# A change to a kernel

A Trainium2 kernel in Tile for eight cores. Each change is traced through the code before it is run; then its result is given, and at the end why.

## The inputs

From the reference program:

~~~python
kernel_name = 'mk_hybrid_d1_jaxref_r8_ff60ff'
~~~

The reference program's inputs, by name, type and shape, before any split over the cores:

~~~text
L0_attn_a_x: bfloat16 [8, 256, 256]
L0_attn_a_q_a_w: bfloat16 [192, 256]
L0_attn_a_q_b_w: bfloat16 [2048, 192]
L0_attn_a_kv_a_w: bfloat16 [128, 256]
L0_attn_a_kv_b_w: bfloat16 [3072, 64]
L0_attn_a_o_w: bfloat16 [256, 2048]
L0_attn_b_wq: bfloat16 [256, 16, 128]
L0_attn_b_wk: bfloat16 [256, 16, 128]
L0_attn_b_wv: bfloat16 [256, 16, 128]
L0_attn_b_wo: bfloat16 [16, 128, 256]
L0_ffn_Wg: bfloat16 [8, 256, 256]
L0_ffn_Wu: bfloat16 [8, 256, 256]
L0_ffn_Wd: bfloat16 [8, 256, 256]
L0_ffn_Wr: bfloat16 [256, 8]
L0_ffn_temperature: bfloat16 [1]
~~~

## The kernel

This version passes the check below.

~~~python
from collections import deque
import numpy as np
import ml_dtypes
from concourse import mybir
import concourse.bass as bass
F = mybir.dt.float32
B = mybir.dt.bfloat16
A = mybir.ActivationFunctionType
O = mybir.AluOpType
E = mybir.EngineType
BF = ml_dtypes.bfloat16
CENTER = 1.0 / np.e
LOWER = 0.5 - np.log(4.0 / 3.0)
def input_shard_spec():
    return {"L0_attn_a_x": (("core_a", "core_b", "hbm"), None, None)}
def _consts():
    ident = np.eye(128, dtype=np.float32)
    perm = np.zeros((128, 384), np.float32)
    for j in range(64):
        perm[j, j] = perm[j, 64 + j] = 1.0
        perm[64 + j, 128 + j] = perm[64 + j, 192 + j] = 1.0
    for i in range(32):
        for base in (256, 320):
            perm[64 + 2 * i + 1, base + 2 * i] = -1.0
            perm[64 + 2 * i, base + 2 * i + 1] = 1.0
    t = np.arange(256, dtype=np.float32)[None, :]
    tha = (1.0 / 10000.0 ** (np.arange(0, 64, 2, dtype=np.float32) / 64)).astype(np.float32)
    anga = tha[(np.arange(128) % 64) // 2][:, None] * t
    thb = np.power(np.float32(10000.0), -np.arange(64, dtype=np.float32) / 64)
    angb = thb[np.arange(128) % 64][:, None] * t
    c0 = np.concatenate([ident, perm], 1).astype(BF)
    c1 = np.concatenate([np.cos(anga), np.sin(anga), np.cos(angb), np.sin(angb), -np.sin(angb)], 1).astype(BF)
    return c0, c1
def kernel(tc, ins, outs):
    nc = tc.nc
    V, S, G, T = nc.vector, nc.scalar, nc.gpsimd, nc.tensor
    out = outs[0]
    c0, c1 = _consts()
    c0d = nc.inline_tensor(c0, name="const_perm")
    c1d = nc.inline_tensor(c1, name="const_rope")
    with tc.sbuf_pool(name="wts", bufs=1) as wp, tc.sbuf_pool(name="acts", bufs=1) as ap_, \
            tc.sbuf_pool(name="work", bufs=4) as wk, tc.sbuf_pool(name="work6", bufs=6) as wk6, tc.sbuf_pool(name="work8", bufs=10) as w8, tc.sbuf_pool(name="work2", bufs=2) as w2p, tc.sbuf_pool(name="small", bufs=4) as sm, tc.psum_pool(name="ps", bufs=8) as pp:
        def ps(shape, dt=F):
            return pp.tile(shape, dt, tag="ps", name="ps")
        def bc(ap, n):
            return ap.unsqueeze(1).to_broadcast([128, n, ap.shape[-1]])
        x0 = ap_.tile([128, 2, 256], B, name="x0")
        nc.sync.dma_start(out=x0[:], in_=ins["L0_attn_a_x"][0].rearrange("(t p) e -> p t e", p=128))
        C0 = wp.tile([128, 512], B, name="C0")
        nc.scalar.dma_start(out=C0[:], in_=c0d[:, :])
        kva = wp.tile([128, 256], B, name="kva")
        nc.sync.dma_start(out=kva[:], in_=ins["L0_attn_a_kv_a_w"][:, :])
        qa = wp.tile([96, 2, 256], B, name="qa")
        nc.scalar.dma_start(out=qa[:], in_=ins["L0_attn_a_q_a_w"].rearrange("(t p) e -> p t e", p=96))
        kvb = ins["L0_attn_a_kv_b_w"].rearrange("(h j) c -> j h c", j=192)
        bd = wp.tile([128, 16, 128], B, name="bd")
        nc.scalar.dma_start(out=bd[0:64, :, 0:64], in_=kvb[0:64])
        qb = [wp.tile([128, 4, 192], B, name=f"qb{g}") for g in range(4)]
        qbv = ins["L0_attn_a_q_b_w"].rearrange("(h p) r -> p h r", p=128)
        C1 = wp.tile([128, 5, 256], B, name="C1")
        c1v = c1d[:, :].rearrange("p (a t) -> p a t", a=5)
        for g in range(4):
            nc.sync.dma_start(out=qb[g][:], in_=qbv[:, g * 4:(g + 1) * 4, :])
            if g == 0:
                nc.sync.dma_start(out=C1[:, 0:2, :], in_=c1v[:, 0:2, :])
        ow = [ap_.tile([128, 2048], B, name=f"ow{c}", tag=f"big{c}") for c in range(2)]
        for c in range(2):
            nc.sync.dma_start(out=ow[c][:], in_=ins["L0_attn_a_o_w"].rearrange("(c p) f -> c p f", p=128)[c])
        kvbv = wp.tile([128, 16, 64], B, name="kvbv")
        nc.sync.dma_start(out=kvbv[:], in_=kvb[64:192])
        wr = wp.tile([128, 2, 8], B, name="wr")
        nc.sync.dma_start(out=wr[:], in_=ins["L0_ffn_Wr"].rearrange("(c p) e -> p c e", p=128))
        tmp_t = wp.tile([128, 1], B, name="tmp_t")
        nc.sync.dma_start(out=tmp_t[:], in_=ins["L0_ffn_temperature"][None, :].to_broadcast([128, 1]))
        wg = wp.tile([128, 2, 8, 256], B, name="wg")
        wu = wp.tile([128, 2, 8, 256], B, name="wu")
        wd = wp.tile([128, 2, 8, 256], B, name="wd")
        for e0 in (0, 4):
            for wt, nm in ((wg, "L0_ffn_Wg"), (wu, "L0_ffn_Wu"), (wd, "L0_ffn_Wd")):
                for c in range(2):
                    nc.sync.dma_start(out=wt[:, c, e0:e0 + 4, :],
                                      in_=ins[nm][e0:e0 + 4].rearrange("e (c p) f -> c p e f", p=128)[c])
        nc.sync.dma_start(out=C1[:, 2:5, :], in_=c1v[:, 2:5, :])
        wq = wp.tile([128, 2, 2, 16, 64], B, name="wq")
        wk_ = wp.tile([128, 2, 2, 16, 64], B, name="wk")
        wv = wp.tile([128, 2, 2048], B, name="wv")
        wo = wp.tile([128, 16, 256], B, name="wo")
        for wt, nm in ((wq, "L0_attn_b_wq"), (wk_, "L0_attn_b_wk")):
            src = ins[nm].rearrange("(c p) h (eo d) -> c p eo h d", p=128, eo=2)
            for c in range(2):
                for eo in range(2):
                    nc.sync.dma_start(out=wt[:, c, eo], in_=src[c][:, eo])
        nc.sync.dma_start(out=wv[:], in_=ins["L0_attn_b_wv"].rearrange("(c p) h d -> p c (h d)", p=128))
        nc.sync.dma_start(out=wo[:], in_=ins["L0_attn_b_wo"].rearrange("h p m -> p h m"))
        ident = C0[:, 0:128]
        perm = C0[:, 128:512]
        cosa, sina, cosb = C1[:, 0, :], C1[:, 1, :], C1[:, 2, :]
        sinpm = C1[:, 3:5, :]
        msched = tc.manual_schedule(engines={E.PE, E.Activation, E.DVE, E.Pool})
        msched.__enter__()
        wrm = wp.tile([128, 512], B, name="wrm")
        V.memset(wrm[:], 0.0)
        mhalf = wp.tile([128, 1], F, name="mhalf")
        G.memset(mhalf[:], -0.5)
        G.memset(bd[0:64, :, 64:128], 0.0)
        G.memset(bd[64:128, :, 0:64], 0.0)
        m8c = [wp.tile([128, 8], F, name=f"m8c{i}") for i in range(2)]
        for m in m8c:
            V.memset(m[:], -2.0)
        cbias = wp.tile([128, 1], F, name="cbias")
        V.memset(cbias[:], 0.5 - CENTER)
        dmy = wp.tile([128, 1], F, name="dmy")
        V.memset(dmy[:], 0.0)
        cv = ap_.tile([128, 2, 65], B, name="cv")
        G.memset(cv[:, :, 64:65], 1.0)
        vs = [ap_.tile([128, 16, 129], B, name=f"vs{t}") for t in range(2)]
        for t in range(2):
            G.memset(vs[t][:, :, 128:129], 1.0)
        wr32 = wp.tile([128, 2, 8], F, name="wr32")
        id32 = wp.tile([128, 128], F, name="id32")
        hrtmp = wp.tile([128, 1], F, name="hrtmp")
        def preload(func):
            S.activation(sm.tile([128, 1], F, name="dmo", tag="dmo")[:], dmy[:], func)
        pw_ = ps([128, 512])
        def warm(n):
            for _ in range(n):
                T.matmul(pw_[:], lhsT=wrm[:, 0:128], rhs=wrm[:], start=True, stop=True)
        bg = deque()
        def tick(n=1):
            for _ in range(n):
                if bg:
                    bg.popleft()()
        def flush():
            while bg:
                tick()
        def ln_ops(xt, xn):
            st = sm.tile([128, 6], F, name="st", tag="st")
            mv = sm.tile([128, 2], F, name="mv", tag="mv")
            rs = sm.tile([128, 1], F, name="rs", tag="rs")
            return [
                lambda: V.bn_stats(st[:], xt),
                lambda: V.bn_aggr(mv[:], st[:]),
                lambda: (V.tensor_scalar(rs[:], mv[:, 1:2], 1e-5, None, op0=O.add),
                         G.tensor_tensor(rs[:], rs[:], mhalf[:], op=O.pow)),
                lambda: V.tensor_scalar(xn[:], xt, mv[:, 0:1], rs[:], op0=O.subtract, op1=O.mult),
            ]
        def lnT(xn, xnT, x32=None):
            pt = ps([128, 2, 128], xn.dtype)
            for c in range(2):
                T.transpose(pt[:, c, :], xn[:, c * 128:(c + 1) * 128], ident if x32 is None else id32[:])
            S.copy(xnT, pt[:])
            if x32 is not None:
                V.tensor_copy(x32, pt[:])
        def route_ops(x32, t, wb):
            def tl(nm, n=8):
                return sm.tile([128, n], F, name=nm, tag="r_" + nm)
            th, nd, m1, w0, mx, mr, fb, se = [tl(n) for n in ("th", "nd", "m1", "w0", "mx", "mr", "fb", "se")]
            tt = tl("tt", 16)
            ws, ne, S1 = [tl(n, 1) for n in ("ws", "ne", "S1")]
            w = sm.tile([128, 8], B, name="w", tag="r_w")
            def spread(e0):
                pw = ps([128, 4, 128])
                for j in range(4):
                    T.matmul(pw[:, j, :], lhsT=w[:, e0 + j:e0 + j + 1].to_broadcast([128, 128]), rhs=ident, start=True, stop=True)
                S.copy(wb[:, e0:e0 + 4, :], pw[:])
            def first():
                z = ps([128, 8])
                for c in range(2):
                    T.matmul(z[:], lhsT=x32[:, c, :], rhs=wr32[:, c, :], start=c == 0, stop=c == 1)
                S.activation(th[:], z[:], A.Tanh, scale=hrtmp[:])
            return [
                first,
                lambda: (S.activation(nd[:], th[:], A.Abs, scale=0.5, bias=cbias[:]),
                         V.tensor_scalar(m1[:], th[:], 2.0 * LOWER - 1.0, None, op0=O.is_ge)),
                lambda: (S.activation(tt[:, 0:8], nd[:], A.Tanh, scale=5.0),
                         S.activation(tt[:, 8:16], nd[:], A.Tanh, scale=0.5 / 0.3),
                         V.scalar_tensor_tensor(m1[:], th[:], 0.0, m1[:], op0=O.is_le, op1=O.mult)),
                lambda: V.tensor_scalar(tt[:], tt[:], 1.0, 0.5, op0=O.add, op1=O.mult),
                lambda: V.reciprocal(tt[:], tt[:]),
                lambda: (V.max(mx[:], tt[:, 8:16]),
                         V.scalar_tensor_tensor(w0[:], tt[:, 0:8], 1.0, m1[:], op0=O.subtract, op1=O.mult, accum_out=ws[:])),
                lambda: V.tensor_copy(m8c[t][:, 0:2], mx[:, 0:2]),
                lambda: (V.match_replace(out=mr[:], in_to_replace=m8c[t][:], in_values=tt[:, 8:16], imm_value=1.0),
                         V.tensor_scalar(ne[:], ws[:], 1e-8, None, op0=O.is_lt)),
                lambda: V.tensor_tensor(fb[:], tt[:, 8:16], mr[:], op=O.subtract),
                lambda: V.scalar_tensor_tensor(se[:], fb[:], ne[:], w0[:], op0=O.mult, op1=O.add, accum_out=S1[:]),
                lambda: V.tensor_scalar(S1[:], S1[:], 1e-8, None, op0=O.max),
                lambda: V.reciprocal(S1[:], S1[:]),
                lambda: V.tensor_scalar(w[:], se[:], S1[:], None, op0=O.mult),
            ], (lambda: spread(0), lambda: spread(4))
        def gu(xnT, e, hU, between=lambda: None):
            pg = ps([128, 2, 2, 128])
            for i, wt in enumerate((wg, wu)):
                for f in range(2):
                    for c in range(2):
                        T.matmul(pg[:, i, f, :], lhsT=wt[:, c, e, f * 128:(f + 1) * 128], rhs=xnT[:, c, :], start=c == 0, stop=c == 1)
            between()
            sg = wk6.tile([128, 2, 128], B, name="sg", tag="s1")
            S.activation(sg[:], pg[:, 0], A.Silu)
            between()
            V.tensor_tensor(hU[:], pg[:, 1], sg[:], op=O.mult)
        def weigh(en, hT, hU, wb, e):
            en.tensor_tensor(hT[:], hU[:], bc(wb[:, e, :], 2), op=O.mult)
        def down(po, hT, e):
            for f in range(2):
                T.matmul(po[:], lhsT=hT[:, f, :], rhs=wd[:, f, e, :], start=e == 0 and f == 0, stop=e == 7 and f == 1)
        def ffn_plain(xs, xo):
            for t in range(2):
                xn = w2p.tile([128, 256], F, name="xnp", tag="accP0")
                xnT = wk.tile([128, 2, 128], B, name="xnTp", tag="t1")
                x32 = w2p.tile([128, 2, 128], F, name="x32p", tag="accP1")
                wb = wk.tile([128, 8, 128], B, name="wbp", tag="wbp", bufs=1)
                for op in ln_ops(xs[t][:], xn):
                    op()
                lnT(xn, xnT[:], x32[:])
                ops, sp = route_ops(x32, t, wb)
                for op in (*ops, *sp):
                    op()
                po = ps([128, 256])
                for e in range(8):
                    hT = wk.tile([128, 2, 128], B, name="hTp", tag="t2")
                    gu(xnT, e, hT)
                    weigh(V, hT, hT, wb, e)
                    down(po, hT, e)
                V.tensor_tensor(xo[t][:], po[:], xs[t][:], op=O.add)
        def ffn(xs, xo, first, mid, pool_until):
            N = 16
            xn = [w2p.tile([128, 256], F, name="xn32", tag="xn32") for _ in range(2)]
            xnT = [w2p.tile([128, 2, 128], B, name="xnT", tag="xnTf") for _ in range(2)]
            x32 = [w2p.tile([128, 2, 128], F, name="x32", tag="x32") for _ in range(2)]
            wb = [w2p.tile([128, 8, 128], B, name="wb", tag="wb") for _ in range(2)]
            hU, hT, po = {}, {}, {}
            first(xn[0])
            lnT(xn[0], xnT[0][:], x32[0][:])
            l1 = ln_ops(xs[1][:], xn[1])
            (r0, s0), (r1, s1) = [route_ops(x32[t], t, wb[t]) for t in range(2)]
            bg.extend([l1[0], r0[0], l1[1], l1[2], r0[1], r0[2], l1[3]] + r0[3:])
            todo_w, todo_d = deque(), deque()
            n = 0
            while n < N or todo_w or todo_d:
                if n == 5:
                    lnT(xn[1], xnT[1][:], x32[1][:])
                if n == 7:
                    bg.extend(r1)
                if n == 12:
                    flush()
                    for f in s1:
                        f()
                mid(n)
                if n == 8:
                    for f in s0:
                        f()
                nd = len(todo_d)
                for _ in range(min(2, len(todo_w)) if n >= 9 else 0):
                    m = todo_w.popleft()
                    hT[m] = wk.tile([128, 2, 128], B, name="hT", tag="s3")
                    weigh(G if m % 2 == 0 and m < pool_until else V, hT[m], hU.pop(m), wb[m // 8], m % 8)
                    todo_d.append(m)
                if n < N:
                    hU[n] = w8.tile([128, 2, 128], B, name="hU", tag="s2")
                    todo_w.append(n)
                    gu(xnT[n // 8], n % 8, hU[n], lambda: tick(2))
                    if n == N - 1:
                        preload(A.Exp)
                for _ in range(min(2, nd)):
                    m = todo_d.popleft()
                    t, e = divmod(m, 8)
                    if e == 0:
                        po[t] = ps([128, 256])
                    down(po[t], hT.pop(m), e)
                    if e == 7:
                        V.tensor_tensor(xo[t][:], po[t][:], xs[t][:], op=O.add)
                tick(2)
                n += 1
            flush()
        warm(6)
        xnA = [w2p.tile([128, 256], B, name="xnb", tag="xnb") for t in range(2)]
        la, lb = [ln_ops(x0[:, t, :], xnA[t]) for t in range(2)]
        la[0](); lb[0](); la[1](); lb[1](); la[2](); lb[2]()
        V.tensor_copy(bd[64:128, :, 64:128], ident[64:128, 64:128].unsqueeze(1).to_broadcast([64, 16, 64]))
        la[3](); lb[3]()
        qaT = wp.tile([128, 2, 256], B, name="qaT")
        kw = wp.tile([128, 2, 384], B, name="kw")
        for c in range(2):
            pk = ps([128, 384])
            T.matmul(pk[:], lhsT=kva[:, c * 128:(c + 1) * 128], rhs=perm, start=True, stop=True)
            S.copy(kw[:, c, :], pk[:])
        pt = ps([128, 2, 192], B)
        for c in range(2):
            for t in range(2):
                T.transpose(pt[:, c, t * 96:(t + 1) * 96], qa[:, t, c * 128:(c + 1) * 128], ident[0:96, 0:96])
        S.copy(qaT[:, :, 0:192], pt[:])
        S.copy(qaT[:, :, 192:256], pt[:, :, 128:192])
        warm(2)
        xnTa = ap_.tile([128, 2, 256], B, name="xnTa")
        for t in range(2):
            lnT(xnA[t], xnTa[:, :, t * 128:(t + 1) * 128])
        w2a = [wp.tile([128, 2, 4, 64], B, name=f"w2a{g}") for g in range(4)]
        w2b = [wp.tile([128, 4, 64], B, name=f"w2b{g}") for g in range(4)]
        def w2prep(g):
            pa = ps([128, 4, 2, 64])
            for j in range(4):
                T.matmul(pa[:, j], lhsT=qb[g][:, j, 0:128], rhs=bd[:, 4 * g + j, :], start=True, stop=True)
            pb = ps([128, 4, 64])
            for j in range(4):
                for k in range(2):
                    T.matmul(pb[64 * k:64 * k + 64, j], lhsT=qb[g][:, j, 128:192], rhs=bd[:, 4 * g + j, 64 * k:64 * k + 64], start=True, stop=True)
            S.copy(w2a[g][:].rearrange("p k h d -> p h k d"), pa[:])
            V.tensor_copy(w2b[g][:], pb[:])
        pq = ps([128, 2, 256])
        for m in range(2):
            for c in range(2):
                T.matmul(pq[:, m, :], lhsT=qaT[:, c, m * 128:(m + 1) * 128], rhs=xnTa[:, c, :], start=c == 0, stop=c == 1)
        xq = ap_.tile([128, 2, 256], B, name="xq")
        S.copy(xq[:], pq[:])
        w2prep(0)
        pkk = ps([128, 2, 256])
        pkc = ps([128, 512])
        for m in range(2):
            for c in range(2):
                T.matmul(pkk[:, m, :], lhsT=kw[:, c, (m + 1) * 128:(m + 2) * 128], rhs=xnTa[:, c, :], start=c == 0, stop=c == 1)
        for c in range(2):
            T.matmul(pkc[:, 0:256], lhsT=kw[:, c, 0:128], rhs=xnTa[:, c, :], start=c == 0, stop=c == 1)
        for t in range(2):
            for c in range(2):
                T.matmul(pkc[:, 256 + t * 64:256 + (t + 1) * 64], lhsT=xnTa[:, c, t * 128:(t + 1) * 128], rhs=kw[:, c, 0:64], start=c == 0, stop=c == 1)
        kc = ap_.tile([128, 256], B, name="kc")
        k1 = ap_.tile([128, 256], B, name="k1")
        k2 = ap_.tile([128, 256], B, name="k2")
        kt_ = ap_.tile([128, 4, 256], B, name="kt")
        V.tensor_tensor(kt_[:, 0:2, :], pkk[:], bc(cosa, 2), op=O.mult)
        V.tensor_tensor(kt_[:, 2:4, :], pkk[:], bc(sina, 2), op=O.mult)
        S.copy(kc[:], pkc[:, 0:256])
        S.copy(cv[:, :, 0:64], pkc[:, 256:384].rearrange("p (t c) -> p t c", t=2))
        V.tensor_tensor(k1[:], kt_[:, 0, :], kt_[:, 3, :], op=O.add)
        V.tensor_tensor(k2[:], kt_[:, 2, :], kt_[:, 1, :], op=O.subtract)
        owT = [ap_.tile([128, 8, 256], B, name=f"owT{i}", tag=f"big{2 + i}") for i in range(2)]
        wvo = wp.tile([128, 8, 256], B, name="wvo")
        def prep_owT(g):
            po = ps([128, 4, 256], B)
            for j in range(4):
                h = g * 4 + j
                for c in range(2):
                    T.transpose(po[:, j, c * 128:(c + 1) * 128], ow[c][:, h * 128:(h + 1) * 128], ident)
            S.copy(owT[g // 2][:, (g % 2) * 4:(g % 2) * 4 + 2, :], po[:, 0:2])
            V.tensor_copy(owT[g // 2][:, (g % 2) * 4 + 2:(g % 2) * 4 + 4, :], po[:, 2:4])
        def prep_wvo(g):
            pw = ps([128, 2, 256])
            for j in range(2):
                h = 4 * g + 2 * j
                T.matmul(pw[0:64, j, :], lhsT=kvbv[:, h, :], rhs=owT[h // 8][:, h % 8, :], start=True, stop=True)
                T.matmul(pw[64:128, j, :], lhsT=kvbv[:, h + 1, :], rhs=owT[h // 8][:, h % 8 + 1, :], start=True, stop=True)
            (S.copy if g % 2 else V.tensor_copy)(wvo[:, 2 * g:2 * g + 2, :], pw[:])
        pta, on, oTa, ptb, onb, oTb = [], [], [], [], [], []
        def alloc_a():
            pta[:] = [ap_.tile([128, 2, 256], B, name=f"pta{h}", tag=f"pt{h}") for h in range(16)]
            on[:] = [ap_.tile([128, 16, 64], B, name=f"ona{t}", tag=f"on{t}") for t in range(2)]
            oTa[:] = [ap_.tile([128, 8, 128], B, name=f"oTa{t}", tag=f"oT{t}") for t in range(2)]
        def alloc_b():
            ptb[:] = [ap_.tile([128, 384], B, name=f"ptb{h}", tag=f"pt{h}") for h in range(16)]
            onb[:] = [ap_.tile([128, 16, 128], B, name=f"onb{t}", tag=f"on{t}") for t in range(2)]
            oTb[:] = [ap_.tile([128, 16, 128], B, name=f"oTb{t}", tag=f"oT{t}") for t in range(2)]
        alloc_a()
        recA = ap_.tile([128, 2, 16], F, name="recA")
        qs = {}
        def a_q(g):
            pc, pr = ps([128, 2, 256]), ps([128, 2, 256])
            for j in range(2):
                T.matmul(pc[:, j], lhsT=w2a[g][:, 0, 2 * j:2 * j + 2, :], rhs=xq[:, 0, :], start=j == 0, stop=False)
                T.matmul(pr[:, j], lhsT=w2a[g][:, 1, 2 * j:2 * j + 2, :], rhs=xq[:, 0, :], start=j == 0, stop=False)
            for j in range(2):
                T.matmul(pc[:, j], lhsT=w2b[g][0:64, 2 * j:2 * j + 2, :], rhs=xq[0:64, 1, :], start=False, stop=j == 1)
                T.matmul(pr[:, j], lhsT=w2b[g][64:128, 2 * j:2 * j + 2, :], rhs=xq[64:128, 1, :], start=False, stop=j == 1)
            qc = wk.tile([128, 2, 256], B, name="qc", tag="t1")
            q1 = wk.tile([128, 2, 256], B, name="q1", tag="t2")
            q2 = wk.tile([128, 2, 256], B, name="q2", tag="t3")
            S.copy(qc[:], pc[:])
            V.tensor_tensor(q1[:], pr[:], bc(cosa, 2), op=O.mult)
            V.tensor_tensor(q2[:], pr[:], bc(sina, 2), op=O.mult)
            qs[g] = (qc, q1, q2)
        def a_s(p):
            sc = [ps([128, 2, 256]), ps([128, 2, 256])]
            for k in range(2):
                for n, (kk, qq) in enumerate(zip((kc, k1, k2), qs[p // 2])):
                    for h in range(2):
                        r = slice(64 * h, 64 * h + 64)
                        T.matmul(sc[h][:, k, :], lhsT=kk[r, k * 128:(k + 1) * 128], rhs=qq[r, p % 2, :], start=n == 0, stop=n == 2)
            for h in range(2):
                S.activation(pta[2 * p + h][:], sc[h][:], A.Exp)
        def a_av(t, h0, nh):
            po = ps([128, nh, 65])
            for j in range(nh):
                for k in range(2):
                    T.matmul(po[:, j, :], lhsT=pta[h0 + j][:, k, t * 128:(t + 1) * 128], rhs=cv[:, k, :], start=k == 0, stop=k == 1)
            rc = recA[:, t, h0:h0 + nh]
            V.reciprocal(rc, po[:, :, 64])
            V.tensor_tensor(on[t][:, h0:h0 + nh, :], po[:, :, 0:64], rc.unsqueeze(2).to_broadcast([128, nh, 64]), op=O.mult)
        def a_T(t, p0, np_):
            pt = ps([128, np_, 128], B)
            for j in range(np_):
                p = p0 + j
                T.transpose(pt[:, j, :], on[t][:, 2 * p:2 * p + 2, :], ident)
            S.copy(oTa[t][:, p0:p0 + np_, :], pt[:])
        po_a = {}
        def a_o(t, p0, np_, xin, xo):
            if p0 == 0:
                po_a[t] = ps([128, 256])
            for p in range(p0, p0 + np_):
                T.matmul(po_a[t][:], lhsT=oTa[t][:, p, :], rhs=wvo[:, p, :], start=p == 0, stop=p == 7)
            if p0 + np_ == 8:
                V.tensor_tensor(xo[:], po_a[t][:], xin, op=O.add)
        def xt(nm, dt=F):
            return [ap_.tile([128, 256], dt, name=f"{nm}_{t}") for t in range(2)]
        x1, x2, x3, mine = xt("x1"), xt("x2"), xt("x3"), xt("mine", B)
        a_q(0)
        w2prep(1)
        for p in range(8):
            if p == 1:
                V.tensor_copy(id32[:], ident)
                V.tensor_copy(wr32[:], wr[:])
                V.reciprocal(hrtmp[:], tmp_t[:])
                V.tensor_scalar(hrtmp[:], hrtmp[:], 0.5, None, op0=O.mult)
            if p in (1, 3, 5):
                a_q(p // 2 + 1)
            a_s(p)
            if p in (0, 2):
                w2prep(2 + p // 2)
            if p >= 1:
                a_av(0, 2 * (p - 1), 2)
            if 1 <= p <= 4:
                prep_owT(p - 1)
            if 2 <= p <= 5:
                prep_wvo(p - 2)
            if p in (3, 5, 7):
                a_av(1, 4 * ((p - 3) // 2), 4)
            if p == 5:
                a_T(0, 0, 4)
            if p == 6:
                a_o(0, 0, 4, None, None)
        preload(A.Silu)
        a_av(0, 14, 2)
        a_T(1, 0, 4)
        a_T(0, 4, 4)
        a_o(1, 0, 4, None, None)
        a_o(0, 4, 4, x0[:, 0, :], x1[0])
        def first1(xn):
            ops = ln_ops(x1[0][:], xn)
            ops[0]()
            ops[1]()
            ops[2]()
            a_av(1, 12, 4)
            ops[3]()
            a_T(1, 4, 4)
            a_o(1, 4, 4, x0[:, 1, :], x1[1])
        xnB = [w2p.tile([128, 256], B, name="xnb", tag="xnb") for t in range(2)]
        xnTb = [ap_.tile([128, 2, 128], B, name=f"xnTb{t}") for t in range(2)]
        def mid1(n):
            if n == 14:
                bg.extend(ln_ops(x2[0][:], xnB[0]))
            if n == 17:
                flush()
                lnT(xnB[0], xnTb[0][:])
        ffn(x1, x2, first1, mid1, 14)
        alloc_b()
        recB = ap_.tile([128, 2, 16], F, name="recB")
        qk2 = [ap_.tile([128, 2, 2, 2, 256], B, name=f"qk{i}", tag=f"big{i}") for i in range(4)]
        qk = [qk2[p // 2][:, p % 2] for p in range(8)]
        def b_qk(p, t, pool_add):
            ts = slice(t * 128, (t + 1) * 128)
            pe = ps([128, 2, 2, 128])
            for i, wt in enumerate((wq, wk_)):
                for eo in range(2):
                    for c in range(2):
                        T.matmul(pe[:, i, eo, :], lhsT=wt[:, c, eo, 2 * p:2 * p + 2, :], rhs=xnTb[t][:, c, :], start=c == 0, stop=c == 1)
            qe = wk.tile([128, 4, 128], B, name="qe", tag="t1")
            ca = wk.tile([128, 2, 2, 128], B, name="ca", tag="t2")
            sb_ = wk.tile([128, 2, 2, 128], B, name="sb_", tag="t3")
            S.copy(qe[:], pe[:].rearrange("p a b t -> p (a b) t"))
            def mul():
                V.tensor_tensor(ca[:].rearrange("p a b t -> p (a b) t"), qe[:], bc(cosb[:, ts], 4), op=O.mult)
                V.tensor_tensor(sb_[:], qe[:].rearrange("p (a b) t -> p a b t", a=2), sinpm[:, :, ts].unsqueeze(1).to_broadcast([128, 2, 2, 128]), op=O.mult)
            def add():
                en = G if pool_add else V
                for eo in range(2):
                    en.tensor_tensor(qk[p][:, :, eo, ts], ca[:, :, eo, :], sb_[:, :, 1 - eo, :], op=O.add)
            return mul, add
        def b_v(t, g, eng):
            pv = ps([128, 512])
            for c in range(2):
                T.matmul(pv[:], lhsT=xnTb[t][:, c, :], rhs=wv[:, c, g * 512:(g + 1) * 512], start=c == 0, stop=c == 1)
            (S.copy if eng == "s" else V.tensor_copy)(vs[t][:, 4 * g:4 * g + 4, 0:128], pv[:].rearrange("p (h d) -> p h d", h=4))
        def b_s(p):
            sc = [ps([128, 384]), ps([128, 384])]
            for kt, (oc, qs_) in enumerate(((slice(0, 256), slice(0, 256)), (slice(256, 384), slice(128, 256)))):
                for eo in range(2):
                    for h in range(2):
                        r = slice(64 * h, 64 * h + 64)
                        T.matmul(sc[h][:, oc], lhsT=qk[p][r, 1, eo, kt * 128:(kt + 1) * 128], rhs=qk[p][r, 0, eo, qs_], start=eo == 0, stop=eo == 1)
            for h in range(2):
                pt = ptb[2 * p + h]
                S.activation(pt[:], sc[h][:], A.Exp, scale=1.0 / 128.0)
                dg = pt[:].rearrange("p (a b) -> p a b", b=128)[:, 0:3:2, :]
                G.affine_select(dg, dg, pattern=[[0, 2], [1, 128]], compare_op=O.is_ge, fill=0.0, base=0, channel_multiplier=-1)
        def b_av(t, h0, nh):
            po = ps([128, nh, 129])
            for j in range(nh):
                pt = ptb[h0 + j]
                if t == 0:
                    T.matmul(po[:, j, :], lhsT=pt[:, 0:128], rhs=vs[0][:, h0 + j, :], start=True, stop=True)
                else:
                    T.matmul(po[:, j, :], lhsT=pt[:, 128:256], rhs=vs[0][:, h0 + j, :], start=True, stop=False)
                    T.matmul(po[:, j, :], lhsT=pt[:, 256:384], rhs=vs[1][:, h0 + j, :], start=False, stop=True)
            rc = recB[:, t, h0:h0 + nh]
            V.reciprocal(rc, po[:, :, 128])
            V.tensor_tensor(onb[t][:, h0:h0 + nh, :], po[:, :, 0:128], rc.unsqueeze(2).to_broadcast([128, nh, 128]), op=O.mult)
        def b_T(t, h0, nh):
            pT = ps([128, nh, 128], B)
            for j in range(nh):
                T.transpose(pT[:, j, :], onb[t][:, h0 + j, :], ident)
            S.copy(oTb[t][:, h0:h0 + nh, :], pT[:])
        po_b = {}
        def b_o(t, h0, nh):
            if h0 == 0:
                po_b[t] = ps([128, 256])
            for h in range(h0, h0 + nh):
                T.matmul(po_b[t][:], lhsT=oTb[t][:, h, :], rhs=wo[:, h, :], start=h == 0, stop=h == 15)
            if h0 + nh == 16:
                V.tensor_tensor(x3[t][:], po_b[t][:], x2[t][:], op=O.add)
        bg.extend(ln_ops(x2[1][:], xnB[1]))
        adds = deque()
        def rope(p, t):
            mul, add = b_qk(p, t, p % 2 == 1)
            tick(1)
            mul()
            adds.append(add)
            if len(adds) > 1:
                adds.popleft()()
        for p in range(8):
            rope(p, 0)
            if p % 2 == 1:
                b_v(0, p // 2, "s")
            if p == 6:
                flush()
                lnT(xnB[1], xnTb[1][:])
        av0 = [(0, 3), (3, 3), (6, 3), (9, 3), (12, 3), (15, 1)]
        for p in range(8 + 4):
            if p < 8:
                rope(p, 1)
            if p == 8:
                adds.popleft()()
            if p < 8 and p % 2 == 1:
                b_v(1, p // 2, "v")
            if p in (3, 5, 7, 9):
                b_s(p - 3)
                b_s(p - 2)
            if p in (6, 8, 10):
                for _ in range(2 if p < 10 else 1):
                    b_av(0, *av0.pop(0))
            if p == 10:
                b_T(0, 0, 8)
        preload(A.Silu)
        b_av(1, 0, 3)
        b_av(0, *av0.pop(0))
        b_av(1, 3, 3)
        b_o(0, 0, 8)
        b_T(0, 8, 8)
        b_av(1, 6, 3)
        b_o(0, 8, 8)
        def first2(xn):
            ops = ln_ops(x3[0][:], xn)
            ops[0]()
            ops[1]()
            ops[2]()
            b_av(1, 9, 3)
            b_T(1, 0, 8)
            ops[3]()
            b_av(1, 12, 3)
            b_av(1, 15, 1)
            b_o(1, 0, 8)
            b_T(1, 8, 8)
            b_o(1, 8, 8)
        inr = [wp.tile([128, 32], F, name=f"inr{i}") for i in range(2)]
        cnt = sm.tile([128, 1], F, name="cnt")
        ones = sm.tile([128, 1], F, name="ones")
        V.memset(ones[:], 1.0)
        flag = sm.tile([1, 1], mybir.dt.int32, name="flag")
        def in_range(i, rec):
            r = rec[:].rearrange("p a b -> p (a b)")
            V.tensor_scalar(inr[i][:], r, 1e-20, None, op0=O.is_ge)
            V.scalar_tensor_tensor(inr[i][:], r, 1e20, inr[i][:], op0=O.is_le, op1=O.mult)
        def find_flag():
            in_range(0, recA)
            in_range(1, recB)
            V.tensor_tensor(inr[0][:], inr[0][:], inr[1][:], op=O.add)
            V.tensor_reduce(cnt[:], inr[0][:], axis=mybir.AxisListType.X, op=O.add)
        def find_flag2():
            pf = ps([128, 1])
            T.matmul(pf[0:1, :], lhsT=cnt[:], rhs=ones[:], start=True, stop=True)
            V.tensor_scalar(flag[:], pf[0:1, :], 8191.5, None, op0=O.is_lt)
        def softmax_T(sc, dst, t, scale, causal):
            sf = w2p.tile([128, 256], F, name="sf", tag="es")
            V.tensor_scalar(sf[:], sc, scale, None, op0=O.mult)
            if causal:
                G.affine_select(sf[:], sf[:], pattern=[[-1, 256]], compare_op=O.is_ge, fill=-1e30, base=t * 128, channel_multiplier=1)
            nm = sm.tile([128, 1], F, name="nm", tag="st")
            V.tensor_reduce(nm[:], sf[:], axis=mybir.AxisListType.X, op=O.max)
            V.tensor_scalar(nm[:], nm[:], -1.0, None, op0=O.mult)
            pe = w2p.tile([128, 256], B, name="pe", tag="xnb")
            S.activation(pe[:], sf[:], A.Exp, bias=nm[:])
            for k in range(2):
                if dst(k) is not None:
                    pt = ps([128, 128], B)
                    T.transpose(pt[:], pe[:, k * 128:(k + 1) * 128], ident)
                    V.tensor_copy(dst(k), pt[:])
        def with_max():
            alloc_a()
            for p in range(8):
                if p % 2 == 0:
                    a_q(p // 2)
                for h in range(2):
                    r = slice(64 * h, 64 * h + 64)
                    for t in range(2):
                        ts = slice(t * 128, (t + 1) * 128)
                        sc = ps([128, 256])
                        for n, (kk, qq) in enumerate(zip((kc, k1, k2), qs[p // 2])):
                            T.matmul(sc[:], lhsT=qq[r, p % 2, ts], rhs=kk[r, :], start=n == 0, stop=n == 2)
                        softmax_T(sc[:], lambda k: pta[2 * p + h][:, k, ts], t, 1.0, False)
            for t in range(2):
                for h0 in range(0, 16, 4):
                    a_av(t, h0, 4)
                a_T(t, 0, 4)
                a_T(t, 4, 4)
                a_o(t, 0, 4, None, None)
                a_o(t, 4, 4, x0[:, t, :], x1[t])
            ffn_plain(x1, x2)
            alloc_b()
            xnB = [w2p.tile([128, 256], B, name="xnb", tag="xnb") for t in range(2)]
            for t in range(2):
                for op in ln_ops(x2[t][:], xnB[t]):
                    op()
                lnT(xnB[t], xnTb[t][:])
                for p in range(8):
                    mul, add = b_qk(p, t, False)
                    mul()
                    add()
                for g in range(4):
                    b_v(t, g, "v")
            for h in range(16):
                p, r = h // 2, slice(64 * (h % 2), 64 * (h % 2) + 64)
                for t in range(2):
                    ts = slice(t * 128, (t + 1) * 128)
                    sc = ps([128, 256])
                    for eo in range(2):
                        T.matmul(sc[:], lhsT=qk[p][r, 0, eo, ts], rhs=qk[p][r, 1, eo, :], start=eo == 0, stop=eo == 1)
                    softmax_T(sc[:], lambda k: (ptb[h][:, 0:128] if k == 0 else None) if t == 0 else ptb[h][:, 128 + k * 128:256 + k * 128], t, 1.0 / 128.0, True)
            for t in range(2):
                for h0 in range(0, 15, 3):
                    b_av(t, h0, 3)
                b_av(t, 15, 1)
                b_T(t, 0, 8)
                b_T(t, 8, 8)
                b_o(t, 0, 8)
                b_o(t, 8, 8)
        ffn(x3, mine, first2, lambda n: find_flag() if n == 3 else find_flag2() if n == 9 else None, 8)
        msched.__exit__(None, None, None)
        rv = nc.values_load(flag[0:1, 0:1], engines=[E.PE, E.Activation, E.DVE, E.Pool, E.SP], min_val=0, max_val=1)
        with tc.If(rv != 0, preferred_fallthrough_block=False):
            with tc.For_i(0, 1, iteration_sync="reg_based"):
                with_max()
                ffn_plain(x3, mine)
        every = [ap_.tile([128, 8, 256], B, name=f"every{t}", tag=f"big{t}") for t in range(2)]
        with tc.collective(replica_groups=[list(range(8))], shared_outs=[every[0][:], every[1][:]], sems=2) as cc:
            for t in range(2):
                cc.remote_dma_broadcast_einops(every[t][:], mine[t][:], remote_sem=cc.sems[t], repeat="R p f -> S p R f")
            for t in range(2):
                cc.wait_inc(cc.sems[t], 16, acquire=[every[t][:]])
        for t in range(2):
            nc.sync.dma_start(out=out.rearrange("r (t p) e -> t p r e", p=128)[t], in_=every[t][:])
~~~

## The check

Each version is built for the chip and then run in the instruction-level simulator with its race detector on. The run must end, and the outputs must be finite and agree with the reference within bounds. A version can fail by a data race, a semaphore race, a deadlock, NaN or inf, wrong values, a read of memory that it has not written, or a refusal by the build. The simulator fills memory that was never written with NaN and refuses most reads of bytes that still belong to an earlier tile. Tile gives a tile its slot at its first write; tiles of one tag take their slots in the order in which the code first writes them, while other ready work may be reordered; a deadlock over slots is found when the kernel is built. The race detector takes semaphore waits and drains, with what follows from them, as order. Queue order serves between TensorE's matmuls and transposes, except in the row-tile case below; on another engine it does not order a compute instruction's write after an earlier compute instruction's read, whatever the distance. It also counts as data races, when nothing orders them, two engines on one PSUM bank and 32-partition quadrant, reads included; two matmuls from different row tiles of one tiling mode into one bank and quadrant; and two Pool instructions in which different Q7 cores both read or both write the same 16 partitions, the cores being counted from each operand's start partition. A wait on an engine's compute instruction covers its earlier compute instructions. Most reads of SBUF or PSUM bytes last written under another tensor's name are refused, padding included.

## Change 1, to the kernel above

~~~diff
--- before.py
+++ after.py
@@ -223,7 +223,7 @@
                     weigh(V, hT, hT, wb, e)
                     down(po, hT, e)
                 V.tensor_tensor(xo[t][:], po[:], xs[t][:], op=O.add)
-        def ffn(xs, xo, first, mid, pool_until):
+        def ffn(xs, xo, first, mid, pool_until, l1_at, lnT1_at, z1_at, s0_at, s1_at, after=None):
             N = 16
             xn = [w2p.tile([128, 256], F, name="xn32", tag="xn32") for _ in range(2)]
             xnT = [w2p.tile([128, 2, 128], B, name="xnT", tag="xnTf") for _ in range(2)]
@@ -234,24 +234,26 @@
             lnT(xn[0], xnT[0][:], x32[0][:])
             l1 = ln_ops(xs[1][:], xn[1])
             (r0, s0), (r1, s1) = [route_ops(x32[t], t, wb[t]) for t in range(2)]
-            bg.extend([l1[0], r0[0], l1[1], l1[2], r0[1], r0[2], l1[3]] + r0[3:])
+            bg.extend([l1[0], r0[0], l1[1], l1[2], r0[1], r0[2], l1[3]] + r0[3:] if l1_at == 0 else r0)
             todo_w, todo_d = deque(), deque()
             n = 0
             while n < N or todo_w or todo_d:
-                if n == 5:
+                if n == l1_at and n:
+                    bg.extendleft(l1[::-1])
+                if n == lnT1_at:
                     lnT(xn[1], xnT[1][:], x32[1][:])
-                if n == 7:
+                if n == z1_at:
                     bg.extend(r1)
-                if n == 12:
+                if n == s1_at:
                     flush()
                     for f in s1:
                         f()
                 mid(n)
-                if n == 8:
+                if n == s0_at:
                     for f in s0:
                         f()
                 nd = len(todo_d)
-                for _ in range(min(2, len(todo_w)) if n >= 9 else 0):
+                for _ in range(min(2, len(todo_w)) if n > s0_at else 0):
                     m = todo_w.popleft()
                     hT[m] = wk.tile([128, 2, 128], B, name="hT", tag="s3")
                     weigh(G if m % 2 == 0 and m < pool_until else V, hT[m], hU.pop(m), wb[m // 8], m % 8)
@@ -260,8 +262,8 @@
                     hU[n] = w8.tile([128, 2, 128], B, name="hU", tag="s2")
                     todo_w.append(n)
                     gu(xnT[n // 8], n % 8, hU[n], lambda: tick(2))
-                    if n == N - 1:
-                        preload(A.Exp)
+                    if n == N - 1 and after is not None:
+                        preload(after)
                 for _ in range(min(2, nd)):
                     m = todo_d.popleft()
                     t, e = divmod(m, 8)
@@ -357,7 +359,7 @@
             on[:] = [ap_.tile([128, 16, 64], B, name=f"ona{t}", tag=f"on{t}") for t in range(2)]
             oTa[:] = [ap_.tile([128, 8, 128], B, name=f"oTa{t}", tag=f"oT{t}") for t in range(2)]
         def alloc_b():
-            ptb[:] = [ap_.tile([128, 384], B, name=f"ptb{h}", tag=f"pt{h}") for h in range(16)]
+            ptb[:] = [[ap_.tile([128, 2, 128 * (t + 1)], B, name=f"ptb{t}_{i}", tag=f"pt{8 * t + i}") for i in range(8)] for t in range(2)]
             onb[:] = [ap_.tile([128, 16, 128], B, name=f"onb{t}", tag=f"on{t}") for t in range(2)]
             oTb[:] = [ap_.tile([128, 16, 128], B, name=f"oTb{t}", tag=f"oT{t}") for t in range(2)]
         alloc_a()
@@ -460,7 +462,7 @@
             if n == 17:
                 flush()
                 lnT(xnB[0], xnTb[0][:])
-        ffn(x1, x2, first1, mid1, 14)
+        ffn(x1, x2, first1, mid1, 14, 0, 5, 7, 8, 12, A.Exp)
         alloc_b()
         recB = ap_.tile([128, 2, 16], F, name="recB")
         qk2 = [ap_.tile([128, 2, 2, 2, 256], B, name=f"qk{i}", tag=f"big{i}") for i in range(4)]
@@ -480,39 +482,37 @@
                 V.tensor_tensor(ca[:].rearrange("p a b t -> p (a b) t"), qe[:], bc(cosb[:, ts], 4), op=O.mult)
                 V.tensor_tensor(sb_[:], qe[:].rearrange("p (a b) t -> p a b t", a=2), sinpm[:, :, ts].unsqueeze(1).to_broadcast([128, 2, 2, 128]), op=O.mult)
             def add():
-                en = G if pool_add else V
-                for eo in range(2):
-                    en.tensor_tensor(qk[p][:, :, eo, ts], ca[:, :, eo, :], sb_[:, :, 1 - eo, :], op=O.add)
+                (G if pool_add else V).tensor_tensor(qk[p][:, :, :, ts], ca[:], sb_[:, :, ::-1, :], op=O.add)
             return mul, add
-        def b_v(t, g, eng):
+        def b_v(t, g):
             pv = ps([128, 512])
             for c in range(2):
                 T.matmul(pv[:], lhsT=xnTb[t][:, c, :], rhs=wv[:, c, g * 512:(g + 1) * 512], start=c == 0, stop=c == 1)
-            (S.copy if eng == "s" else V.tensor_copy)(vs[t][:, 4 * g:4 * g + 4, 0:128], pv[:].rearrange("p (h d) -> p h d", h=4))
-        def b_s(p):
-            sc = [ps([128, 384]), ps([128, 384])]
-            for kt, (oc, qs_) in enumerate(((slice(0, 256), slice(0, 256)), (slice(256, 384), slice(128, 256)))):
-                for eo in range(2):
-                    for h in range(2):
-                        r = slice(64 * h, 64 * h + 64)
-                        T.matmul(sc[h][:, oc], lhsT=qk[p][r, 1, eo, kt * 128:(kt + 1) * 128], rhs=qk[p][r, 0, eo, qs_], start=eo == 0, stop=eo == 1)
+            S.copy(vs[t][:, 4 * g:4 * g + 4, 0:128], pv[:].rearrange("p (h d) -> p h d", h=4))
+        def b_pt(t, h, kt):
+            return ptb[t][2 * (h // 4) + h % 2][:, (h % 4) // 2, kt * 128:(kt + 1) * 128]
+        def b_s(t, j):
+            sc = [ps([128, 2, t + 1, 128]) for _ in range(2)]
+            for a in range(2):
+                for kt in range(t + 1):
+                    for eo in range(2):
+                        for h in range(2):
+                            r = slice(64 * h, 64 * h + 64)
+                            T.matmul(sc[h][:, a, kt, :], lhsT=qk[2 * j + a][r, 1, eo, kt * 128:(kt + 1) * 128],
+                                     rhs=qk[2 * j + a][r, 0, eo, t * 128:(t + 1) * 128], start=eo == 0, stop=eo == 1)
             for h in range(2):
-                pt = ptb[2 * p + h]
-                S.activation(pt[:], sc[h][:], A.Exp, scale=1.0 / 128.0)
-                dg = pt[:].rearrange("p (a b) -> p a b", b=128)[:, 0:3:2, :]
+                pt = ptb[t][2 * j + h]
+                S.activation(pt[:], sc[h][:].rearrange("p a k q -> p a (k q)"), A.Exp, scale=1.0 / 128.0)
+                dg = pt[:, :, t * 128:(t + 1) * 128]
                 G.affine_select(dg, dg, pattern=[[0, 2], [1, 128]], compare_op=O.is_ge, fill=0.0, base=0, channel_multiplier=-1)
-        def b_av(t, h0, nh):
-            po = ps([128, nh, 129])
-            for j in range(nh):
-                pt = ptb[h0 + j]
-                if t == 0:
-                    T.matmul(po[:, j, :], lhsT=pt[:, 0:128], rhs=vs[0][:, h0 + j, :], start=True, stop=True)
-                else:
-                    T.matmul(po[:, j, :], lhsT=pt[:, 128:256], rhs=vs[0][:, h0 + j, :], start=True, stop=False)
-                    T.matmul(po[:, j, :], lhsT=pt[:, 256:384], rhs=vs[1][:, h0 + j, :], start=False, stop=True)
-            rc = recB[:, t, h0:h0 + nh]
+        def b_av(t, p):
+            po = ps([128, 2, 129])
+            for i in range(2):
+                for kt in range(t + 1):
+                    T.matmul(po[:, i, :], lhsT=b_pt(t, 2 * p + i, kt), rhs=vs[kt][:, 2 * p + i, :], start=kt == 0, stop=kt == t)
+            rc = recB[:, t, 2 * p:2 * p + 2]
             V.reciprocal(rc, po[:, :, 128])
-            V.tensor_tensor(onb[t][:, h0:h0 + nh, :], po[:, :, 0:128], rc.unsqueeze(2).to_broadcast([128, nh, 128]), op=O.mult)
+            return lambda: V.tensor_tensor(onb[t][:, 2 * p:2 * p + 2, :], po[:, :, 0:128], rc.unsqueeze(2).to_broadcast([128, 2, 128]), op=O.mult)
         def b_T(t, h0, nh):
             pT = ps([128, nh, 128], B)
             for j in range(nh):
@@ -528,57 +528,54 @@
                 V.tensor_tensor(x3[t][:], po_b[t][:], x2[t][:], op=O.add)
         bg.extend(ln_ops(x2[1][:], xnB[1]))
         adds = deque()
-        def rope(p, t):
-            mul, add = b_qk(p, t, p % 2 == 1)
-            tick(1)
-            mul()
-            adds.append(add)
-            if len(adds) > 1:
-                adds.popleft()()
-        for p in range(8):
-            rope(p, 0)
-            if p % 2 == 1:
-                b_v(0, p // 2, "s")
-            if p == 6:
+        def b_step(n):
+            late = []
+            if n == 8:
                 flush()
                 lnT(xnB[1], xnTb[1][:])
-        av0 = [(0, 3), (3, 3), (6, 3), (9, 3), (12, 3), (15, 1)]
-        for p in range(8 + 4):
-            if p < 8:
-                rope(p, 1)
-            if p == 8:
+            for t in range(2):
+                m = n - 8 * t
+                if 3 <= m <= 9 and m % 2 == 1:
+                    b_s(t, (m - 3) // 2)
+            if n < 16:
+                mul, add = b_qk(n % 8, n // 8, n % 2 == 0)
+            for t in range(2):
+                m = n - 8 * t
+                if 4 <= m <= 11:
+                    late.append(b_av(t, m - 4))
+                if 7 <= m <= 13 and m % 2 == 1:
+                    b_T(t, 2 * (m - 7), 4)
+                if 8 <= m <= 14 and m % 2 == 0:
+                    b_o(t, 2 * (m - 8), 4)
+            if n < 16 and n % 2 == 1:
+                b_v(n // 8, (n % 8) // 2)
+            tick(1)
+            if adds:
                 adds.popleft()()
-            if p < 8 and p % 2 == 1:
-                b_v(1, p // 2, "v")
-            if p in (3, 5, 7, 9):
-                b_s(p - 3)
-                b_s(p - 2)
-            if p in (6, 8, 10):
-                for _ in range(2 if p < 10 else 1):
-                    b_av(0, *av0.pop(0))
-            if p == 10:
-                b_T(0, 0, 8)
-        preload(A.Silu)
-        b_av(1, 0, 3)
-        b_av(0, *av0.pop(0))
-        b_av(1, 3, 3)
-        b_o(0, 0, 8)
-        b_T(0, 8, 8)
-        b_av(1, 6, 3)
-        b_o(0, 8, 8)
+            if n < 16:
+                mul()
+                adds.append(add)
+            for f in late:
+                f()
+            tick(1)
+        for n in range(15):
+            b_step(n)
         def first2(xn):
             ops = ln_ops(x3[0][:], xn)
-            ops[0]()
-            ops[1]()
-            ops[2]()
-            b_av(1, 9, 3)
-            b_T(1, 0, 8)
+            for f in ops[:3]:
+                f()
+            b_step(15)
             ops[3]()
-            b_av(1, 12, 3)
-            b_av(1, 15, 1)
-            b_o(1, 0, 8)
-            b_T(1, 8, 8)
-            b_o(1, 8, 8)
+            b_step(16)
+        def mid2(n):
+            if n < 6:
+                b_step(17 + n)
+            if n == 0:
+                preload(A.Silu)
+            if n == 10:
+                find_flag()
+            if n == 13:
+                find_flag2()
         inr = [wp.tile([128, 32], F, name=f"inr{i}") for i in range(2)]
         cnt = sm.tile([128, 1], F, name="cnt")
         ones = sm.tile([128, 1], F, name="ones")
@@ -644,7 +641,7 @@
                     mul()
                     add()
                 for g in range(4):
-                    b_v(t, g, "v")
+                    b_v(t, g)
             for h in range(16):
                 p, r = h // 2, slice(64 * (h % 2), 64 * (h % 2) + 64)
                 for t in range(2):
@@ -652,16 +649,15 @@
                     sc = ps([128, 256])
                     for eo in range(2):
                         T.matmul(sc[:], lhsT=qk[p][r, 0, eo, ts], rhs=qk[p][r, 1, eo, :], start=eo == 0, stop=eo == 1)
-                    softmax_T(sc[:], lambda k: (ptb[h][:, 0:128] if k == 0 else None) if t == 0 else ptb[h][:, 128 + k * 128:256 + k * 128], t, 1.0 / 128.0, True)
-            for t in range(2):
-                for h0 in range(0, 15, 3):
-                    b_av(t, h0, 3)
-                b_av(t, 15, 1)
+                    softmax_T(sc[:], lambda k: b_pt(t, h, k) if k <= t else None, t, 1.0 / 128.0, True)
+            for t in range(2):
+                for p in range(8):
+                    b_av(t, p)()
                 b_T(t, 0, 8)
                 b_T(t, 8, 8)
                 b_o(t, 0, 8)
                 b_o(t, 8, 8)
-        ffn(x3, mine, first2, lambda n: find_flag() if n == 3 else find_flag2() if n == 9 else None, 8)
+        ffn(x3, mine, first2, mid2, 8, 6, 8, 9, 5, 13)
         msched.__exit__(None, None, None)
         rv = nc.values_load(flag[0:1, 0:1], engines=[E.PE, E.Activation, E.DVE, E.Pool, E.SP], min_val=0, max_val=1)
         with tc.If(rv != 0, preferred_fallthrough_block=False):
~~~

### Trace

1. The hunks, in order.
 - `ffn` gains `l1_at, lnT1_at, z1_at, s0_at, s1_at, after`, which replace the constants 5, 7, 8, 12 and the Exp preload. It touches the `bg` order and tags "s2" (10 slots), "s3" (4), "ps" (8 banks).
 - `alloc_b`: `ptb[t][i]` is [128, 2, 128(t+1)] bf16 on tags pt0..pt15.
 - `b_qk.add`: one instruction with `sb_[:, :, ::-1, :]`.
 - `b_v`: always ScalarE. New `b_pt`; `b_s(t, j)` covers head pairs 2j and 2j+1; `b_av(t, p)` returns its multiply.
 - `b_step(n)` for n = 0..22 replaces the loops; `first2` and `mid2` call steps 15 to 22.
 - `with_max` follows the new helpers. The second `ffn` call gets 8, 6, 8, 9, 5, 13.

2. First `ffn` call: 0, 5, 7, 8, 12, Exp. With `l1_at == 0` the conditional spans the whole sum, so the old list is chosen. `n == l1_at and n` is false at 0. `n > s0_at` is n >= 9 as before. This call is unchanged.

3. `b_s` shapes. For t=1, `sc` is [128, 2, 2, 128] fp32 = 2048 bytes, one bank; t=0 takes 1024 bytes. `ptb[1]` is 2·256·2 = 1024 bytes, equal to `pta`'s [128,2,256] bf16; `ptb[0]` is 512. No slot grows.
 - `sc[h][:].rearrange("p a k q -> p a (k q)")` is contiguous and matches `pt` [128,2,128(t+1)].
 - Matmuls alternate h, so rows 0-63 and 64-127 are different row tiles, but `sc[0]` and `sc[1]` are separate tiles in separate banks. Within one bank all four groups use the same row tile.
 - Accumulation: for (a, kt) the pair eo=0 (start), eo=1 (stop) finishes for each h before the next start in that bank. A later start clears bits, not data, as the Trainium skill's PSUM page says, so closed columns survive.

4. Mapping of heads. `b_s(t, j)` writes `ptb[t][2j+h][:, a, ...]` for p = 2j+a, head 2p+h = 4j+2a+h. `b_pt(t, h)` reads `ptb[t][2*(h//4) + h%2][:, (h%4)//2]`: head 4j+2a+h gives 2j+h and a. Column kt·128 matches `(k q)`. They agree.

5. Causal mask. `dg` is the diagonal kt=t, [128, 2, 128], with keys on partitions and queries free; q − partition >= 0 is kept. For t=0 it is the only block; for t=1 block kt=1. Correct.

6. `add`: output `qk[p][:, :, :, ts]` is [128,2,2,128]; `ca` has the same shape; `sb_[:, :, ::-1, :]` swaps eo, matching the old `1 - eo`. Does a negative step make an illegal operand? It lies in dim 2, an element step of −128 beginning at element 128, all inside the tile, and partitions still come from dim 0. The Trainium skill's SBUF page treats later dims as plain element steps and reports a VectorE read backwards. The operand has partition plus three free dims [2,2,128]; `sb_` strides 256, −128, 1, and the output's strides are 512, 256, 1. The previous `mul` already used [128,2,2,128] for `sb_`. A `::-1` slice accepted by the AP class is not shown; nothing printed refuses it. On Pool, each core works on its own partitions; `ca`, `sb_` come from VectorE by semaphore. Closed as far as printed.

7. `b_step` order, t=0. `b_qk(p,0)` is issued at n=p; its `add` is popped at n=p+1. `b_s(0,j)` occurs at n = 2j+3 and needs p=2j, 2j+1. The add of p=2j+1 is appended at n=2j+1 and popped at n=2j+2, before n=2j+3. For j=3, n=9: add of p=7 popped at n=8. Closed.
 For t=1: n=8+p, `b_s(1,j)` at n=11+2j; add for n=15 popped at n=16, before `b_s(1,3)` at n=17. At n=16 `adds` still has one. Keys kt=0 come from t=0. Closed.

8. `b_av(0, p)` at n=p+4 needs j=p//2, issued at 2j+3 <= p+3. Good. V: `b_v(0,g)` at n=2g+1; pair p uses heads 2p, 2p+1, g=p//2, at 2(p//2)+1 < p+4. For t=1, m shifted: `b_v(1,g)` at n=8+2g+1. Closed. `vs[:, :, 128]` ones are set at the start.

9. `b_T(t, 2(m−7), 4)` at m=7,9,11,13: h0 = 0,4,8,12, so pairs h0/2 and h0/2+1 = m−7, m−6. `b_av` of pair m−6 is issued at step m−2, with its multiply run late in that step. Good. `b_o` at m=8,10,12,14: h0 = 0,4,8,12, one step after `b_T`. At m=14, `h0 + nh == 16` writes x3. For t=0 that is n=14; for t=1, n=22.

10. x3 readers. `first2` calls `ops[0]` on `x3[0]` after n=14: written. `x3[1]` is written at n=22, which is `mid2(5)`. `l1` reads `x3[1]` through bn_stats. `l1_at == 6`: `bg.extendleft(l1[::-1])` at loop n=6, after `mid2(5)`. `extendleft` of the reversed list leaves l1[0] first. The `bg` start is `r0`. Order holds.
 `lnT1_at` 8 needs `l1[3]` issued. Each iteration with n<N runs `tick(2)` in both `between` calls plus `tick(2)` at the end: 6 ops. At n=6 the four l1 ops are popped in `gu` and after. So xn[1] is ready by n=8.

11. `b_step` itself calls `tick(1)` twice, in `mid2`. In `first2`, `bg` is empty apart from leftovers: `ln_ops(x2[1])` extended before the loop gives four ops, ticked by n=1, and x2[1] is complete after ffn 1. `flush()` at n=8 then `lnT(xnB[1])`. Closed. Does xnT[1] serve n=8? `lnT` at n=8 precedes `gu` for n=8. Good.

12. r0 timing: 13 ops. n=0: `mid2(0)` ticks 2 then 6: 8; n=1: the rest. `s0` at n=5 needs `w`: done. x32[0] is written by `lnT` before. wr32 fine. `z1_at` 9: r1 extended; x32[1] written at 8. r1's 13 ops are finished by n=11; `s1_at` 13 flushes first. Both match tags "r_*" with bufs=4. r0 and r1 tiles: created in `route_ops` up front, slot at first write, in order.

13. Weigh begins at n=6 (`n > 5`). At n=6, todo_w holds 0..5: six hU live; max tag "s2": at n=5 six, then 2 out and 1 in per trip. Under 10. m>=8 needs wb[1], written by `s1` at n=13. Popped pairs: n=6:0,1; 7:2,3; 8:4,5; 9:6,7; at n=10 todo_w holds 8, 9 (n=8, 9 produced). Is m=8 then weighed at n=10, before `s1` at n=13?
 Counting: at n=6 the queue is 0..5, pop 0,1, push 6; n=7: pop 2,3, push 7; n=8: pop 4,5, push 8; n=9: queue 6,7,8, pop 6,7, push 9; n=10: queue 8,9, pop 8,9. `weigh(..., hU.pop(8), wb[1], 0)` reads `wb[1][:, 0, :]`.

14. Does anything write this `wb[1]` before n=10? Its only writer is `spread` in `s1`, run at `n == s1_at` = 13. In the first call: weigh starts at 9, pops 0,1 at 9, 2,3 at 10, 4,5 at 11, 6,7 at 12, 8,9 at 13, with s1 at 12, so it was safe. In the second call 8 and 9 go at n=10, 10 at n=11 (queue holds only 10), 11 at n=12, all before n=13. So four weighs read `wb[1]` unwritten.

15. What lies there? Tag "wb" in `w2p`, bufs=2: the first ffn's two tiles took both slots. The second call's `wb[1]` has no slot at its first traced use, a read, since Tile gives a slot at the first write. The read precedes any write in program order, so no dependency can make it wait. Either the read is of a tile never written, or of bytes that belong to the first call's wb. That is a read of unwritten or foreign memory. Could the weigh at n=10 be postponed? The pop loop has only `n > s0_at` and `len(todo_w)`; no guard on m.

16. Remaining places. `preload(A.Silu)` in `mid2(0)` is harmless to data. PSUM: `b_av` holds `po` until its late multiply, with one tile per step at most; `po_b[t]` two, `po[t]` in ffn begins at n=7 (nd from n=6), after `po_b[1]` ends at n=5. `pw_` was used only by early `warm`. Step 17+n peaks: `sc` 2, `po` 1, `pT`, `po_b`, `pg`: under 8. `find_flag` at n=10 follows every `b_av` (last at n=19). `with_max` uses `b_pt(t,h,k)` for k<=t, consistent.

17. Forecast. The attention rewrite closes at each place traced. The second `ffn` call with `s0_at=5, s1_at=13` weighs items 8 to 11 at n=10 to 12 from `wb[1]`, whose only writer runs at n=13. This is certain on every schedule, since it is in program order. It is expected to show as a read of memory not written, met ahead of any numeric comparison.

Verdict before the run: it reads memory that it has not written, or goes out of bounds (chance of passing: 4 in 100).

### Result

The version read memory that it had not written, or went out of bounds.

~~~text
concourse.bass_interp.WorkerFailure: Worker process crashed during simulation: 1 (exit code 1), 2 (exit code 1), 3 (exit code 1), 4 (exit code 1), 5 (exit code 1), 6 (exit code 1), 7 (exit code 1), 8 (exit code 1)
Worker 1 raised RuntimeError: Attempt to read data for sbuf tensor wb_1738 (id: 290) accessed memory that's potentially conflicting with
- wb_787 (line 231, id: 120)
(The other workers' errors are in this exception's `raised`, and on stderr.)
~~~

## Trying a fix

Steps 13 to 15 found this fault. `wb_1738` (id 290) is the second `ffn` call's `wb[1]`; `wb_787` (line 231, id 120) is an earlier `wb` holder of those bytes. Items 8 and above must wait for `s1_at`; a guard keeps the change's five numbers.

~~~diff
--- before.py
+++ after.py
@@ -255,4 +255,6 @@
                 nd = len(todo_d)
                 for _ in range(min(2, len(todo_w)) if n > s0_at else 0):
+                    if todo_w[0] >= 8 and n < s1_at:
+                        break
                     m = todo_w.popleft()
                     hT[m] = wk.tile([128, 2, 128], B, name="hT", tag="s3")
~~~

Items 8 to 12 now wait until n=13, after `s1` has written `wb[1]`. At most six `hU` tiles live in ten slots, and `hT` still needs four. The queues drain by n=17, and the first call is unchanged, since its item 8 already went at n=13. The remaining risk is a fault in the attention rewrite that the early stop hid, such as a race or a reversed-slice error; the traced orders make that less likely. Chance of passing: 82 in 100.

The patched version passed the check.

The run confirms the fault and its cure; the patched version was not run on a chip. The guard holds back only the weighs that read `wb[1]`. "Items 8 to 12 now wait until n=13" is inexact: 8 and 9 go at n=13, 10 and 11 at n=14, 12 and 13 at n=15. Given up is the overlap of `weigh` at n=10 to 12 and `down` at n=11 to 13 with `gu`. Setting `s1_at` to 10 is another place, not run.

## Why change 1 failed

The rule comes from the check: most reads of bytes that still belong to an earlier tile are refused, and a tile gets its slot only at its first write. Before the change, `s1` at n=12 came before item 8 at n=13, by the numbers alone and without a guard.

A chip would be harmed, by the code alone: nothing makes a read wait for a write that comes later in program order, so experts 0 to 3 of the second token half (items 8 to 11) would be scaled by other routing weights (not run).

The trace in hindsight. The forecast was right. Steps 13 to 15 decided it: the recounted queue gives items 8 and 9 at n=10, 10 at n=11, 11 at n=12, against a writer at n=13.

Step 16 is false in "(nd from n=6)": `nd` is taken before the weighs, so it is 0 at n=6 and first 2 at n=7. The start of `po[t]` at n=7 still holds. Step 10's "in `gu` and after" is inexact: the two `tick(2)` calls inside `gu` pop all four l1 ops at n=6, and its conclusion holds.

Step 15 left two forms open; the message names the foreign-tile form. The reversed slice in step 6, left closed only "as far as printed", was accepted, as the failing version ran and the patched version, which keeps it, passed.

To carry over. When loop trip numbers become parameters of a software pipeline, recount the queue for each call and compare every consumer's first trip with its own producer's trip; one start guard for two producers, here `s0_at` for both `wb` tiles, covers only the first.
